# A change to a kernel

A Trainium2 kernel in raw Bass. Each change is traced through the code before it is run; then its result is given, and at the end why.

## The inputs

From the reference program:

~~~python
kernel_name = 'mk_lm_tower_d1_tok_ids1024_r4_fa41df'
~~~

The reference program's inputs, by name, type and shape:

~~~text
x: int32 [16, 256]
L0_tok_emb: float32 [8000, 256]
L0_tok_w_q: float32 [256, 256]
L0_tok_w_k: float32 [256, 256]
L0_tok_w_v: float32 [256, 256]
L0_tok_pos_enc: float32 [512, 256]
L0_attn_ln_w: float32 [256]
L0_attn_ln_b: float32 [256]
L0_attn_in_proj_w: float32 [1288, 256]
L0_attn_conv_w: float32 [768, 4]
L0_attn_conv_b: float32 [768]
L0_attn_dt_bias: float32 [8]
L0_attn_A_log: float32 [8]
L0_attn_D: float32 [8]
L0_attn_norm_w: float32 [512]
L0_attn_out_proj_w: float32 [256, 512]
L0_ffn_w_router: float32 [256, 8]
L0_ffn_w1: float32 [8, 256, 1024]
L0_ffn_w2: float32 [8, 1024, 256]
L0_ffn_bias: float32 [1, 1, 256]
~~~

## The kernel

This version passes the check below. Parts that the changes do not touch are left out, as marked.

~~~python
import concourse.bass as bass
from concourse import mybir
from contextlib import ExitStack
F32 = mybir.dt.float32
F32R = mybir.dt.float32r
BF16 = mybir.dt.bfloat16
I32 = mybir.dt.int32
U32 = mybir.dt.uint32
ALU = mybir.AluOpType
ACT = mybir.ActivationFunctionType
AX = mybir.AxisListType
P = 128
EPS = 1e-5
LOG_TERMS = [2 * c for c in (0.1401222997817208, 0.13999570405708373, 0.20010849539480854, 0.333332065661304)]
class Turn:
    def __init__(self, reg, shift=0):
        self.reg, self.shift = reg, shift
    def value(self, factor, rest):
        return self.reg * factor + (self.shift * factor + rest)
class Signal:
    def __init__(self, sem, steps=1, credit=0):
        self.sem, self.steps, self.credit = sem, steps, credit
    def __getitem__(self, p):
        return self.sem
    def now(self, r, p, step=None):
        step = self.steps if step is None else step
        return r.value(2 * self.steps, self.credit - 2 * self.steps + p * self.steps + step)
# ... lines 28 to 35 left out
    def now(self, r, p):
        return r.value(self.per_turn, self.credit)
# ... lines 38 to 40 left out
class Chain:
    def __init__(self, eng, sem, links, r=None, p=0, times=2):
        self.eng, self.sem, self.links, self.count = eng, sem, links, 0
        self.r, self.p, self.times = r, p, times
    def mark(self, ins):
        self.count += 1
        ins.then_inc(self.sem, 1)
        return self.count
    def wait(self, count=None):
        self.eng.wait_ge(self.sem, self.value(self.count if count is None else count))
# ... lines 51 to 54 left out
    def close(self):
        assert self.count == self.links, self.count
# ... lines 57 to 69 left out
def lm_block(nc, tokens, emb, w_qT, w_kT, w_v, pos_encT, ln_w, ln_b, in_wT, conv_w, conv_b, dt_bias, A_log,
# ... lines 71 to 73 left out
    VOCAB, DM = emb.shape
    KD = DM // P
    L = 2 * P
    NB = T // L
    PAIRS = NB // 2
    DI = out_wT.shape[0]
    NH = dt_bias.shape[1]
    HD = DI // NH
    KI = DI // P
    NS = P
    CC = DI + 2 * NS
    MC = CC // P
    TAPS = conv_w.shape[2]
    NE = w_router.shape[2]
    FF = w1.shape[1]
# ... lines 89 to 94 left out
    ROW = slots_dram.shape[1]
    C_W0, C_E0, C_TOK = DM, DM + 2, DM + 3
    assert (L, KD, MC, NS, TAPS) == (256, 2, 6, 128, 4) and NH * P == 1024 and NE == 8 and HD * NH == 4 * P
    FRONT_LINKS, BACK_LINKS, RESIDUAL_LINKS, ROUTING_LINKS, MOE_LINKS, N_EARLY, N_SMALL = 29, 4, 4, 14, 4, 2, 10
    with ExitStack() as ctx:
        def sb(name, shape, dt=F32, c=ctx):
            return c.enter_context(nc.sbuf_tensor(name, shape, dt))
        def sem(name):
            return ctx.enter_context(nc.semaphore(name))
# ... lines 104 to 107 left out
        ident = sb("ident", [P, P])
# ... lines 109 to 119 left out
        fb = lambda name, shape, dt=F32: sb(name, shape, dt, first)
# ... lines 121 to 144 left out
        dskip = fb("dskip", [P, NH])
# ... lines 146 to 155 left out
        def shared(later, *sooner):
            with ExitStack() as own:
                one = [sb(f"{later[0]}{p}", later[1], later[2], own) for p in range(2)]
            sets = [[fb(f"{name}{p}", shape) for name, shape in sooner] for p in range(2)]
# ... lines 160 to 166 left out
        xc = pair("xc", [P, MC, L])
        sz = pair("sz", [P, KD, DI])
        xs = pair("xs", [P, KD, DI])
        xdt = pair("xdt", [P, KD, DI])
        seg_hi, seg = shared(("seg_hi", [P, KD, NH, P], F32R), ("seg", [P, KD, NH, P]))
# ... lines 172 to 177 stand in the diff
        rows = pair("rows", [P, KD, ROW])
        v2T = pair("v2T", [P, KD, L])
        nmax = pair("nmax", [P, KD]); rsum = pair("rsum", [P, KD]); rinv = pair("rinv", [P, KD])
        stats = pair("stats", [P, KD, 6]); mv = pair("mv", [P, KD, 2])
        lnv = pair("lnv", [P, 2, KD]); lnr = pair("lnr", [P, 2, KD]); lnm = pair("lnm", [P, KD])
        hu_s = pair("hu_s", [P, KD]); shift = pair("shift", [P, 2, KD])
# ... lines 184 to 187 left out
        ea = pair("ea", [P, NH]); edec = pair("edec", [P, NH])
# ... lines 189 to 216 left out
        second.close()
        bank = [[ctx.enter_context(nc.psum_tensor(f"bank{p}{i}", [P, 512], F32)) for i in range(4)]
# ... lines 219 to 227 left out
        hold.counts = {nc.vector.engine: sem("dve_held"), nc.gpsimd.engine: sem("pool_held")}
        s_clamped = sem("s_clamped")
        s_below = sem("s_below")
        s_masks = sem("s_masks")
# ... lines 232 to 237 stand in the diff
        s_dump = sem("s_dump")
        idx_ready = signal("idx_ready", 1, 2)
        gathered = dma_signal("gathered", 16 * KD, 16 * KD)
        xT_psum = signal("xT_psum"); xT_ready = signal("xT_ready")
# ... lines 242 to 251 left out
        z_psum = signal("z_psum", 2); sz_ready = signal("sz_ready", 2)
        btg_psum = signal("btg_psum"); bs_ready = signal("bs_ready"); gm_ready = signal("gm_ready")
        xs_psum = signal("xs_psum", 2); xs_ready = signal("xs_ready", 2); xdt_ready = signal("xdt_ready", 2)
        seg_psum = signal("seg_psum", 4); decay_ready = signal("decay_ready", 4)
        edec_ready = signal("edec_ready"); xdec_ready = signal("xdec_ready")
        m_ready = [signal(f"m{c}_ready") for c in range(KD)]; skip_ready = signal("skip_ready", 2)
        yd_psum = signal("yd_psum", 2); yo_psum = signal("yo_psum")
        y_ready = signal("y_ready", 2); ss_ready = signal("ss_ready")
# ... lines 260 to 297 left out
        CHUNK = 2 * KD * FF // CHUNKS
# ... lines 299 to 302 left out
        def bc(ap, shape):
            return ap.to_broadcast(shape)
        GROUPS = (2, 0, 1)
        XBC_BANK, Z_BANK, SEG_BANK = (2, 0, 3), (2, 0), (1, 3, 0, 2)
# ... lines 307 to 313 stand in the diff
        x_bank = bank[1][0:2]
        y_bank = bank[1][2:4]
        block = ctx.enter_context(nc.Block(no_gpsimd_drain=True))
        @block.sync
        def _(sp):
# ... lines 319 to 327 left out
            small = [
                (lnw[:, :], ln_w), (lnb[:, :], ln_b), (alog[:, :], bc(A_log, [P, NH])), (nw[:, :], norm_w),
# ... lines 330 to 339 left out
            sp.dma_start(slots_dram.rearrange("(n p) c -> p n c", p=P),
                         zero_row[:, :].unsqueeze(1).to_broadcast([P, NSLOT // P, ROW])).then_inc(s_fill, 16)
            sp.dma_start(out[T:T + CAP, :].rearrange("(j p) n -> p j n", p=P),
                         zero_row[:, 0:DM].unsqueeze(1).to_broadcast([P, JS, DM])).then_inc(s_dump, 16)
# ... lines 344 to 390 left out
        def _(pool):
# ... lines 392 to 454 left out
            def norm_roots(r, p):
# ... lines 456 to 461 left out
                g.tensor_scalar(hu_s[p][:, :], lnr[p][:, 0, :], 1.0, 1.0, ALU.mult, ALU.add).then_inc(hu_coef[p], 1)
            def segment_inputs(r, p, c):
                pool.wait_ge(a_ready[p], a_ready.now(r, p))
                for part, a_part in ((seg_hi, a_hi), (seg_lo, a_lo)):
                    ins = g.tensor_tensor(part[p][:, c, :, :], bc(tri[:, :].unsqueeze(1), [P, NH, P]),
                                          bc(a_part[p][:, c, :].unsqueeze(2).bitcast(F32), [P, NH, P]), ALU.mult)
                ins.then_inc(seg_in[p], 1)
            def decayed_x(r, p):
                pool.wait_ge(edec_ready[p], edec_ready.now(r, p))
                pool.wait_ge(xdt_ready[p], xdt_ready.now(r, p, 1))
                g.tensor_tensor(xdec[p][:, :].rearrange("p (h d) -> p h d", h=NH),
                                xdt[p][:, 0, :].rearrange("p (h d) -> p h d", h=NH),
                                bc(edec[p][:, :].unsqueeze(2), [P, NH, HD]), ALU.mult).then_inc(xdec_ready[p], 1)
            def skip_x(r, p, c):
                pool.wait_ge(xs_ready[p], xs_ready.now(r, p, c + 1))
# ... lines 477 to 482 stand in the diff
            def second_root(r, p):
                pool.wait_ge(lv2_ready[p], lv2_ready.now(r, p))
                g.tensor_tensor(lr2[p][:, :], lv2[p][:, :], neg_half[:, 0:KD], ALU.pow).then_inc(lr2_ready[p], 1)
                pool.wait_ge(lr2_ready[p], lr2_ready.now(r, p))
                g.tensor_tensor(nm2[p][:, :], lm2[p][:, :], lr2[p][:, :], ALU.mult).then_inc(nm2_ready[p], 1)
            def with_bias(r, p):
                pool.wait_ge(hb_stored[p], hb_stored.before(r, p))
                pool.wait_ge(h2_ready[p], h2_ready.now(r, p))
                g.tensor_tensor(hb[p][:, :, :], h2[p][:, :, :], bc(bias_b[:, :].unsqueeze(1), [P, KD, DM]),
                                ALU.add).then_inc(hb_ready[p], 1)
            def describe_rows(t, p):
                hold(pool, tok_next[p], tok_next.now(t, p, 0))
                hold(pool, ohs_ready[p], ohs_ready.now(t, p))
                g.tensor_copy(rows[p][:, :, C_TOK].bitcast(I32), tok_iota[:, :])
                g.tensor_copy(rows[p][:, :, C_E0], topf[p][:, :, 0])
                g.tensor_tensor(rows[p][:, :, C_W0:C_W0 + 2], top[p][:, :, 0:2],
                                bc(linv[p][:, :].unsqueeze(2), [P, KD, 2]), ALU.mult).then_inc(row_info[p], 1)
                g.tensor_tensor(tok_iota[:, :], tok_iota[:, :], tok_step[:, :], ALU.add).then_inc(tok_next[p], 1)
            def scatter_rows(t, p):
# ... lines 502 to 504 left out
                for c in range(KD):
                    for k in range(2):
                        g.indirect_dma_start(
                            slots_dram, bass.IndirectOffsetOnAxis(ap=slot[p][:, 2 * c + k:2 * c + k + 1], axis=0),
                            rows[p][:, c, :], None, bounds_check=NSLOT - 1, oob_is_err=False)\
                            .then_inc(scattered[p], 16)
            def free_rows(t, p):
                pool.wait_ge(scattered[p], scattered.now(t, p))
                pool.sem_inc(rows_free[p], 1)
            def half(p, f, b, t, nf, final=False):
# ... lines 515 to 529 stand in the diff
                    scatter_rows(t, p)
                    return
                if b:
                    decayed_x(b, q)
                norm_roots(f, p)
# ... lines 535 to 542 stand in the diff
                    scale_w_out()
                if t:
# ... lines 545 to 550 stand in the diff
                if b:
                    gated_root(b, q)
                segment_inputs(f, p, 0)
                if t:
                    free_rows(t, p)
                    with_bias(t, p)
                if b:
                    second_root(b, q)
# ... lines 559 to 566 left out
            def add_rows(n, q, j):
                hold(pool, ye_ready, n * JS + (2 + j + 1 - JS))
                g.indirect_dma_start(out, bass.IndirectOffsetOnAxis(ap=tok_slot[q][:, j:j + 1], axis=0),
                                     ye[q][:, j, :], None, compute_op=ALU.add).then_inc(added, 16)
# ... lines 571 to 601 left out
        def _(act):
            sc = nc.scalar
            act.wait_ge(s_wqk, 1)
            sc.activation(wqk[:, :, :].rearrange("p k n -> p (k n)"), bank[0][0][:, :], ACT.Copy,
                          scale=float(DM) ** -0.5).then_inc(s_wqk, 1)
            def copy(dst, src, signal_, func=ACT.Copy, **kw):
                sc.activation(dst, src, func, **kw).then_inc(signal_, 1)
# ... lines 609 to 619 left out
            def normed(r, p):
                act.wait_ge(hu_coef[p], hu_coef.now(r, p))
                for c in range(KD):
                    ins = sc.activation(hn[p][:, c, :], bank[p][0][:, c * DM:(c + 1) * DM], ACT.Identity,
                                        scale=lnr[p][:, 1, c:c + 1], bias=shift[p][:, 1, c:c + 1])
                ins.then_inc(hn_ready[p], 1)
            def norm_2(t, p):
                act.wait_ge(nm2_ready[p], nm2_ready.now(t, p))
                act.wait_ge(rows_free[p], rows_free.before(t, p))
                for c in range(KD):
                    ins = sc.activation(rows[p][:, c, 0:DM], h2[p][:, c, :], ACT.Identity,
                                        scale=lr2[p][:, c:c + 1], bias=nm2[p][:, c:c + 1])
                ins.then_inc(v2_ready[p], 1)
            def residuals(r, p):
                for c in range(KD):
                    ins = sc.activation(hu[p][:, c, :], bank[p][0][:, c * DM:(c + 1) * DM], ACT.Identity,
                                        scale=hu_s[p][:, c:c + 1], bias=shift[p][:, 0, c:c + 1])
                ins.then_inc(hu_ready[p], 1)
            def mixer_input(r, p):
                act.wait_ge(hnT_psum[p], hnT_psum.now(r, p))
                for dst in (hT_hi, hT):
                    for k in range(KD):
                        ins = sc.activation(dst[p][:, k, :], bank[p][1][:, k * L:(k + 1) * L], ACT.Identity,
                                            scale=lnw[:, k:k + 1], bias=lnb[:, k:k + 1])
# ... lines 644 to 649 left out
            def last_tap(r, p, i):
                j = GROUPS[i]
                act.wait_ge(xbc_psum[p], xbc_psum.now(r, p, i + 1))
                for h in range(2):
                    m = 2 * j + h
                    ins = sc.activation(xc[p][:, m, :], bank[p][XBC_BANK[i]][:, h * L:(h + 1) * L], ACT.Identity,
                                        scale=cw[:, m, TAPS - 1:TAPS], bias=cb[:, m:m + 1])
                ins.then_inc(tap_ready[p], 1)
            def silu_conv(r, p, i):
                j = GROUPS[i]
                act.wait_ge(conv_done[p], conv_done.now(r, p, i + 1))
                both = flat(xc[p][:, 2 * j:2 * j + 2, :])
                copy(both, both, xc_ready[p], ACT.Silu)
# ... lines 663 to 665 left out
            def state_copy(r, p):
                act.wait_ge(btg_psum[p], btg_psum.now(r, p))
                sc.activation(across[p][:, :], bank[1 - p][3][:, 0:P], ACT.Copy)
                copy(ea[p][:, :], bank[1 - p][3][:, 3 * P:3 * P + NH], bs_ready[p])
            def carry_exp(r, p):
                act.wait_ge(bs_ready[p], bs_ready.now(r, p))
                sc.activation(ea[p][:, :], ea[p][:, :], ACT.Exp)
            def state_inputs(r, p):
                act.wait_ge(btg_psum[p], btg_psum.now(r, p))
                sc.activation(across[p][:, :], bank[p][3][:, 0:P], ACT.Copy)
                copy(ea[p][:, :], bank[p][3][:, 3 * P:3 * P + NH], bs_ready[p], ACT.Exp)
            def decay(r, p, i):
                act.wait_ge(seg_psum[p], seg_psum.now(r, p, i + 1))
                c, half_ = i // 2, i % 2
                copy(seg[p][:, c, 4 * half_:4 * half_ + 4, :].rearrange("p h l -> p (h l)"),
                     bank[p][SEG_BANK[i]][:, :], decay_ready[p], ACT.Exp)
# ... lines 682 to 690 stand in the diff
            def square(r, p, c):
                act.wait_ge(y_ready[p], y_ready.now(r, p, c + 1))
                ins = sc.activation(sz[p][:, c, :], y[p][:, c, :], ACT.Square, accum_out=ss[p][:, c:c + 1])
                if c == KD - 1:
                    ins.then_inc(ss_ready[p], 1)
            def squares(r, p):
                act.wait_ge(y_ready[p], y_ready.now(r, p))
                for c in range(KD):
                    square(r, p, c)
            def transposed_y(r, p, c):
                act.wait_ge(yT_psum[p], yT_psum.now(r, p, c + 1))
                copy(flat(yT[p][:, c, :, :]), bank[p][YT_BANK[c]][:, :], yT_ready[p])
            def transposed_rows(t, p):
                act.wait_ge(v2T_psum[p], v2T_psum.now(t, p))
                copy(flat(v2T[p][:, :, :]), bank[p][2][:, :], v2T_ready[p])
            def router_exp(t, p):
                act.wait_ge(lg_ready[p], lg_ready.now(t, p))
                copy(flat(le[p][:, :, :]), flat(lg[p][:, :, :]), le_ready[p], ACT.Exp)
            def half(p, f, b, t, nf, final=False):
                q = 1 - p
                if b and not f:
                    silu_conv(b, q, 0)
# ... lines 713 to 734 stand in the diff
                    silu_conv(b, q, 0)
                if f:
                    query_side(f, p)
                if b:
                    silu_conv(b, q, 1)
                    silu_z(b, q, 0)
                    silu_z(b, q, 1)
                    silu_conv(b, q, 2)
                if f:
                    score_exps(f, p)
                if f and not b:
                    act.wait_ge(s_small, 16 * N_SMALL)
                    sc.activation(neg_a[:, :], alog[:, :], ACT.Exp).then_inc(s_nega, 1)
# ... lines 748 to 793 left out
            def experts(r, last):
                for g in range(2 * NG):
# ... lines 796 to 805 left out
                    if last and g == 2 * NG - 2:
                        for j in (2, 3):
                            act.wait_ge(ye_ready, 2 + JS * (NE - 1) + j)
                            act.wait_ge(y_psum, Y0 + JS * (NE - 1) + j + 1)
                            sc.activation(ye[1][:, j, :], y_bank[j % 2][:, 0:DM], ACT.Copy,
                                          scale=w_slot[1][:, j:j + 1]).then_inc(ye_ready, 1)
# ... lines 812 to 814 left out
            sc.activation(xe_hi[0][:, 1, :], x_bank[1][:, :], ACT.Copy).then_inc(first_high, 1)
            run_experts(sc.Fori, experts)
        @block.vector
        def _(dve):
# ... lines 819 to 826 left out
            prep.wait()
            prep.mark(vc.tensor_tensor(tok_neg[:, :], tok_neg[:, :], tok_all[:, 0:N_TILES], ALU.add))
            prep.wait()
# ... lines 830 to 835 left out
            def embedded(r, p):
                dve.wait_ge(xT_psum[p], xT_psum.now(r, p))
                vc.scalar_tensor_tensor(out=flat(xT[p][:, :, :]), in0=bank[p][3][:, :], scalar=float(DM) ** 0.5,
                                        in1=flat(posT[:, :, :]), op0=ALU.mult, op1=ALU.add).then_inc(xT_ready[p], 1)
            dve.wait_ge(s_early, 16 * N_EARLY)
            embedded(Turn(1), 0)
            def half(p, f, b, t, nf, final=False):
                front = Chain(dve, front_chain, FRONT_LINKS, f, p)
                back = Chain(dve, back_chain, BACK_LINKS, b, 1 - p)
                routing = Chain(dve, routing_chain, ROUTING_LINKS, t, p)
                def norm_stats(ch, p, src, st6, mean_var):
                    for c in range(KD):
                        last = ch.mark(vc.bn_stats(st6[:, c, :], src[:, c, :]))
                    hold(dve, ch.sem, ch.value(last))
                    for c in range(KD):
                        last = ch.mark(vc.bn_aggr(mean_var[:, c, :], st6[:, c, :]))
                    ch.wait()
# ... lines 853 to 856 left out
                def scale_v(r, p):
                    dve.wait_ge(probs_ready[p], probs_ready.now(r, p))
                    front.mark(vc.reciprocal(rinv[p][:, :], rsum[p][:, :]))
                    front.wait()
                    dve.wait_ge(v_psum[p], v_psum.now(r, p))
                    vc.tensor_tensor(v[p][:, :, :], bank[p][2][:, :].rearrange("p (c d) -> p c d", c=KD),
                                     bc(rinv[p][:, :].unsqueeze(2), [P, KD, DM]), ALU.mult).then_inc(v_ready[p], 1)
# ... lines 864 to 874 left out
                def dt_in(r, p):
                    dve.wait_ge(dt_psum[p], dt_psum.now(r, p))
                    vc.tensor_tensor(dty[p][:, :, :], bank[p][1][:, 0:KD * NH].rearrange("p (c h) -> p c h", c=KD),
                                     bc(dtb[:, :].unsqueeze(1), [P, KD, NH]), ALU.add).then_inc(dty_ready[p], 1)
                def softplus(r, p, n):
# ... lines 880 to 884 left out
                    elif n <= terms + 8:
                        front.wait(softplus.last)
# ... lines 887 to 913 left out
                def conv(r, p, i):
# ... lines 915 to 917 left out
                    for back in range(1, TAPS):
                        for h in range(2):
                            m = 2 * j + h
                            if done[h]:
                                front.wait(done[h])
# ... lines 923 to 941 left out
                def mask_scores(r, p, where):
                    dve.wait_ge(bs_ready[p], bs_ready.now(r, p))
                    vc.tensor_tensor(gm[p][:, :, :], bank[where][3][:, P:3 * P].rearrange("p (c l) -> p c l", c=KD),
                                     bc(tri[:, :].unsqueeze(1), [P, KD, P]), ALU.mult).then_inc(gm_ready[p], 1)
                def times_dt_early(r, p, c):
                    dve.wait_ge(xs_psum[p], xs_psum.now(r, p, c + 1))
                    vc.tensor_tensor(heads(xdt[p][:, c, :]), heads(bank[(p, 1 - p)[c]][2][:, :]),
                                     bc(dt_[p][:, c, :].unsqueeze(2), [P, NH, HD]), ALU.mult).then_inc(xdt_ready[p], 1)
                def times_dt(r, p, c):
                    dve.wait_ge(xs_ready[p], xs_ready.now(r, p, c + 1))
                    vc.tensor_tensor(heads(xdt[p][:, c, :]), heads(bank[p][XS_BANK[c]][:, :]),
                                     bc(dt_[p][:, c, :].unsqueeze(2), [P, NH, HD]), ALU.mult).then_inc(xdt_ready[p], 1)
                def decay_scores(r, p, c):
                    dve.wait_ge(decay_ready[p], decay_ready.now(r, p, 2 * c + 2))
                    dve.wait_ge(edec_ready[p], edec_ready.now(r, p))
                    dve.wait_ge(gm_ready[p], gm_ready.now(r, p))
                    vc.tensor_tensor(seg[p][:, c, :, :], seg[p][:, c, :, :], bc(gm[p][:, c, :].unsqueeze(1), [P, NH, P]),
                                     ALU.mult).then_inc(m_ready[c][p], 1)
                def gated(r, p, c, last):
                    dve.wait_ge(sz_ready[p], sz_ready.now(r, p, c + 1))
                    back.wait(last)
                    vc.tensor_tensor(y[p][:, c, :], y[p][:, c, :], sz[p][:, c, :], ALU.mult).then_inc(y_ready[p], 1)
                def first_y(r, p):
                    dve.wait_ge(yd_psum[p], yd_psum.now(r, p, 1))
                    dve.wait_ge(skip_ready[p], skip_ready.now(r, p, 1))
                    own = back.mark(vc.tensor_tensor(y[p][:, 0, :], bank[p][YD_BANK[0]][:, :], xs[p][:, 0, :], ALU.add))
                    gated(r, p, 0, own)
                def carried_y(r, p):
                    dve.wait_ge(yo_psum[p], yo_psum.now(r, p))
                    carried_y.last = back.mark(vc.tensor_tensor(heads(y[p][:, 1, :]), heads(bank[p][3][:, :]),
                                                                bc(ea[p][:, :].unsqueeze(2), [P, NH, HD]), ALU.mult))
                def second_y(r, p):
                    back.wait(carried_y.last)
                    dve.wait_ge(skip_ready[p], skip_ready.now(r, p, 2))
                    back.mark(vc.tensor_tensor(y[p][:, 1, :], y[p][:, 1, :], xs[p][:, 1, :], ALU.add))
                    back.wait()
# ... lines 978 to 983 stand in the diff
                        .then_inc(msq_ready[p], 1)
                def residual_sum(r, p, where):
                    dve.wait_ge(out_psum[p], out_psum.now(r, p))
                    dve.wait_ge(rms_ready[p], rms_ready.now(r, p))
                    dve.wait_ge(hu_ready[p], hu_ready.now(r, p))
                    for c in range(KD):
                        ins = vc.scalar_tensor_tensor(out=h2[p][:, c, :], in0=bank[where][0][:, c * DM:(c + 1) * DM],
                                                      scalar=rms[p][:, c:c + 1], in1=hu[p][:, c, :],
                                                      op0=ALU.mult, op1=ALU.add)
                    ins.then_inc(h2_ready[p], 1)
                def residual_norm(r, p):
                    own = Chain(dve, residual_chain, RESIDUAL_LINKS, r, p)
                    hold(dve, h2_ready[p], h2_ready.now(r, p))
                    norm_stats(own, p, h2[p], stats2[p], mv2[p])
                    vc.tensor_scalar(lm2[p][:, :], mv2[p][:, :, 0], -1.0, None, ALU.mult)
                    vc.tensor_scalar(lv2[p][:, :], mv2[p][:, :, 1], EPS, None, ALU.add).then_inc(lv2_ready[p], 1)
                    own.close()
                def residual(r, p, where):
                    residual_sum(r, p, where)
                    residual_norm(r, p)
                def router_in(t, p):
# ... lines 1005 to 1007 left out
                    routing.wait()
                    vc.tensor_tensor(lg[p][:, :, :], logits, bc(lmax[p][:, :].unsqueeze(2), [P, KD, NE]), ALU.add)\
                        .then_inc(lg_ready[p], 1)
                def router_top(t, p):
                    dve.wait_ge(le_ready[p], le_ready.now(t, p))
                    summed = routing.mark(vc.tensor_reduce(lsum[p][:, :], le[p][:, :, :], AX.X, ALU.add))
                    for c in range(KD):
                        last = routing.mark(vc.max(top[p][:, c, :], le[p][:, c, :]))
                    routing.wait(summed)
                    routing.mark(vc.reciprocal(linv[p][:, :], lsum[p][:, :]))
                    hold(dve, routing.sem, routing.value(last))
                    for c in range(KD):
                        routing.mark(vc.max_index(topi[p][:, c, :], top[p][:, c, :], le[p][:, c, :]))
                    routing.wait()
                    routing.mark(vc.tensor_copy(topf[p][:, :, :], topi[p][:, :, 0:2]))
                    routing.wait()
# ... lines 1024 to 1026 left out
                    routing.wait()
                    vc.tensor_tensor(ohs[p][:, :, :], oh[p][:, :, 0, :], oh[p][:, :, 1, :], ALU.add)\
                        .then_inc(ohs_ready[p], 1)
                def slots_of(t, p):
                    dve.wait_ge(pos_psum[p], pos_psum.now(t, p))
                    dve.wait_ge(slot_ready[p], slot_ready.before(t, p))
                    vc.tensor_tensor(ohp[p][:, :, :, :], oh[p][:, :, :, :],
                                     bc(bank[p][3][:, CHOICES:CHOICES + KD * NE].rearrange("p (c e) -> p c e", c=KD)
                                        .unsqueeze(2), [P, KD, 2, NE]), ALU.mult).then_inc(pos_taken[p], 1)
# ... lines 1036 to 1038 left out
                    routing.wait(summed)
# ... lines 1040 to 1042 left out
                    routing.wait(kept)
# ... lines 1044 to 1046 left out
                    routing.wait(placed)
                    vc.tensor_scalar(slot[p][:, :], sl[p][:, :], float(NSLOT), None, ALU.add).then_inc(slot_ready[p], 1)
                def describe_rows(t, p):
                    dve.wait_ge(tok_next[1 - p], tok_next.now(t, 1 - p))
                    dve.wait_ge(ohs_ready[p], ohs_ready.now(t, p))
                    vc.tensor_copy(rows[p][:, :, C_TOK].bitcast(I32), tok_iota[:, :])
                    vc.tensor_copy(rows[p][:, :, C_E0], topf[p][:, :, 0])
                    vc.tensor_tensor(rows[p][:, :, C_W0:C_W0 + 2], top[p][:, :, 0:2],
                                     bc(linv[p][:, :].unsqueeze(2), [P, KD, 2]), ALU.mult).then_inc(row_info[p], 1)
                def with_bias(r, p):
                    dve.wait_ge(hb_stored[p], hb_stored.before(r, p))
                    vc.tensor_tensor(hb[p][:, :, :], h2[p][:, :, :], bc(bias_b[:, :].unsqueeze(1), [P, KD, DM]),
                                     ALU.add).then_inc(hb_ready[p], 1)
                def count_choices(p):
                    for c in range(KD):
                        routing.mark(vc.tensor_tensor(oh_sum[:, :], oh_sum[:, :], ohs[p][:, c, :], ALU.add))
# ... lines 1063 to 1087 stand in the diff
                    query_max(f, p)
                if b:
                    mask_scores(b, q, q)
                if f:
                    scale_v(f, p)
                if b:
                    times_dt(b, q, 0)
                    decay_scores(b, q, 0)
                if f:
                    norm_1(f, p)
                if f and not b:
                    dve.wait_ge(s_small, 16 * N_SMALL)
                    dve.wait_ge(s_nega, 1)
                    prep.mark(vc.tensor_scalar(neg_a[:, :], neg_a[:, :], -1.0, None, ALU.mult))
                    prep.wait()
# ... lines 1103 to 1151 left out
            prep.wait()
            for m in range(CHUNKS // 2):
                dve.wait_ge(w_high, m + 1)
                at = slice(m * CHUNK, (m + 1) * CHUNK)
# ... lines 1156 to 1161 left out
            def experts(r, last):
                def slot_infos(e, q):
# ... lines 1164 to 1169 left out
                    ch.wait()
                    ch.mark(vc.tensor_tensor(wd[q][:, :], wd[q][:, :], is_first[q][:, :], ALU.mult))
                    ch.wait()
# ... lines 1173 to 1176 left out
                    ch.wait()
# ... lines 1178 to 1243 left out
        def _(pe):
            te = nc.tensor
            def keep_clock(spare, times):
                for _ in range(times):
                    te.matmul(bank[spare][1][:, 0:P], ident[:, :], ident[:, :], start=True, stop=True)
# ... lines 1249 to 1264 left out
            def half(p, f, b, t, nf, final=False):
# ... lines 1266 to 1334 left out
                def state_inputs(r, p, where):
# ... lines 1336 to 1339 left out
                    te.matmul(bank[where][3][:, 0:P], xc[p][:, KI, 0:P], xc[p][:, KI + 1, P:2 * P], start=True, stop=True)
                    for c in range(KD):
                        te.matmul(bank[where][3][:, (c + 1) * P:(c + 2) * P], xc[p][:, KI, c * P:(c + 1) * P],
                                  xc[p][:, KI + 1, c * P:(c + 1) * P], start=True, stop=True)
                    te.matmul(bank[where][3][:, 3 * P:3 * P + NH], tri[:, :], a_[p][:, 1, :], start=True, stop=True)\
                        .then_inc(btg_psum[p], 1)
                def segment_sums(r, p, i):
                    c, half = i // 2, i % 2
                    pe.wait_ge(seg_in[p], seg_in.now(r, p, c + 1))
                    if i == 1:
                        pe.wait_ge(conv_done[p], conv_done.now(r, p, 3))
                        pe.wait_ge(bs_ready[p], bs_ready.now(r, p))
                        pe.wait_ge(gm_ready[p], gm_ready.now(r, p))
# ... lines 1353 to 1359 stand in the diff
                                        part[p][:, c, 4 * half:4 * half + 4, :].rearrange("p h l -> p (h l)"),
                                        start=part is seg_hi, stop=part is seg_lo)
                    ins.then_inc(seg_psum[p], 1)
                def x_to_rows(r, p, c, where=None):
                    if c == 0:
                        pe.wait_ge(sz_ready[p], sz_ready.now(r, p, 1))
                        pe.wait_ge(xc_ready[p], xc_ready.now(r, p))
                    elif where is None:
                        pe.wait_ge(decay_ready[p], decay_ready.now(r, p, 1))
                    transposes(p if where is None else where, XS_BANK[c] if where is None else 2, [xc[p][:, m, c * P:(c + 1) * P] for m in range(KI)])\
                        .then_inc(xs_psum[p], 1)
                def across_chunks(r, p):
                    pe.wait_ge(decay_ready[p], decay_ready.now(r, p, 2))
                    pe.wait_ge(bs_ready[p], bs_ready.now(r, p))
                    pe.wait_ge(xdec_ready[p], xdec_ready.now(r, p))
                    te.matmul(bank[p][3][:, :], across[p][:, :], xdec[p][:, :], start=True, stop=True)\
                        .then_inc(yo_psum[p], 1)
# ... lines 1377 to 1400 stand in the diff
                    for c in range(KD):
                        project_rows(r, p, c, p)
                def to_v2T(t, p):
                    pe.wait_ge(v2_ready[p], v2_ready.now(t, p))
                    if f:
                        pe.wait_ge(v_ready[p], v_ready.now(f, p))
                    transposes(p, 2, [rows[p][:, c, k * P:(k + 1) * P] for k in range(KD) for c in range(KD)])\
                        .then_inc(v2T_psum[p], 1)
                def route(t, p):
                    pe.wait_ge(v2T_ready[p], v2T_ready.now(t, p))
                    for c in range(KD):
                        for k in range(KD):
                            ins = te.matmul(bank[p][3][:, c * NE:(c + 1) * NE], v2T[p][:, k, c * P:(c + 1) * P],
                                            wr[:, k, :], start=(k == 0), stop=(k == KD - 1))
                    ins.then_inc(logit_psum[p], 1)
                def choices_before(t, p):
                    pe.wait_ge(ohs_ready[p], ohs_ready.now(t, p))
                    for c in range(KD):
                        dst = bank[p][3][:, CHOICES + c * NE:CHOICES + (c + 1) * NE]
                        te.matmul(dst, before_b[:, :], ohs[p][:, c, :], start=True, stop=False)
                        for cc in range(c):
                            te.matmul(dst, ones_b[:, :], ohs[p][:, cc, :], start=False, stop=False)
                        ins = te.matmul(dst, ones_b[:, :], oh_sum[:, :], start=False, stop=True)
                    ins.then_inc(pos_psum[p], 1)
                q = 1 - p
                if b and not f:
# ... lines 1427 to 1451 stand in the diff
                    keep_clock(p, LAST["v2T"])
                    to_v2T(t, p)
                    choices_before(t, q)
                    keep_clock(p, LAST["route"])
                    route(t, p)
                    keep_clock(p, LAST["choices"])
                    choices_before(t, p)
                    return
                if not b:
                    keep_clock(q, FILL["t"])
# ... lines 1462 to 1482 left out
                if t:
                    to_v2T(t, p)
                if b:
                    x_to_rows(b, q, 1)
# ... lines 1487 to 1489 left out
                if b:
                    segment_sums(b, q, 3)
                    across_chunks(b, q)
                    own_chunk(b, q, 0)
                if not b:
                    keep_clock(q, FILL["hT"])
                if f:
                    to_hT(f, p)
                if b:
# ... lines 1499 to 1510 stand in the diff
                        pe.wait_ge(yT_ready[q], yT_ready.now(b, q, 1))
                    to_xT(nf, q)
                if f:
                    project_channels(f, p, 1)
                if b:
# ... lines 1516 to 1522 stand in the diff
            pe.wait_ge(s_wqk, 2)
            pe.wait_ge(s_early, 16 * N_EARLY)
            pe.wait_ge(s_below, 1)
            run_batches(te.Fori, half, PAIRS)
            keep_clock(0, 38)
            pe.wait_ge(part_done, 1)
            pe.sem_inc(y_psum, Y0)
            def three(out_, hi, lo, rhi, rlo, first_, last_):
                te.matmul(out_, hi, rhi, start=first_, stop=False)
                te.matmul(out_, hi, rlo, start=False, stop=False)
                return te.matmul(out_, lo, rhi, start=False, stop=last_)
            def experts(r, last):
                def turn_x(g):
                    q, half_ = g // NG % 2, g % NG
                    loaded = xe_loaded[half_]
                    pe.wait_ge(loaded[q], loaded.now(Turn(r, g // (2 * NG)), q))
# ... lines 1539 to 1544 left out
                def first_product(g):
# ... lines 1546 to 1548 left out
                    for m in range(KF):
                        i = KF * g + m
                        pe.wait_ge(hhi_ready, r * PER_TURN + (i + 1 - PER_TURN))
                        for k in range(KD):
                            at = slice(k * FF + m * P, k * FF + (m + 1) * P)
# ... lines 1554 to 1556 left out
                def second_product(g):
                    q = g // NG
                    pe.wait_ge(w2_split, r * 2 + (q - 1))
                    for j in range(4):
                        pe.wait_ge(ye_ready, r * (2 * JS) + (4 * g + j + 1 - 2 * JS))
                        for m in range(KF):
                            if j == 0:
                                pe.wait_ge(hlo_ready, r * PER_TURN + (2 + KF * g + m + 1 - PER_TURN))
                            at = slice(m * DM, (m + 1) * DM)
# ... lines 1566 to 1628 left out
~~~

## The check

Each version is built for the chip and then run in the instruction-level simulator with its race detector on. The run must end, and the outputs must be finite and agree with the reference within bounds. A version can fail by a data race, a semaphore race, a deadlock, NaN or inf, wrong values, a read of memory that it has not written, or a refusal by the build. The simulator fills memory that was never written with NaN and refuses most reads of bytes that still belong to an earlier tile.

## Change 1, to the kernel above

~~~diff
--- before.py
+++ after.py
@@ -172,6 +172,7 @@
         seg_lo, y, yT = shared(("seg_lo", [P, KD, NH, P], F32R), ("y", [P, KD, DI]), ("yT", [P, KD, KI, P]))
         gm = pair("gm", [P, KD, P])
         across = pair("across", [P, P])
+        skip_diag = fb("skip_diag", [P, KI, P])
         xdec = pair("xdec", [P, DI])
         h2 = pair("h2", [P, KD, DM])
         hb = pair("hb", [P, KD, DM])
@@ -232,6 +233,7 @@
         s_mask0 = sem("s_mask0")
         s_prep = sem("s_prep")
         s_nega = sem("s_nega")
+        s_diag = sem("s_diag")
         s_wqk = sem("s_wqk")
         s_template = sem("s_template")
         s_fill = sem("s_fill")
@@ -307,7 +309,7 @@
         CHOICES = KD * NE
         XS_BANK, YD_BANK, YT_BANK = (2, 1), (1, 0), (3, 1)
         FILL = dict(t=4, scores=4, attend=5, hT=18, dt=8)
-        DRAIN = dict(state=2, out=2)
+        DRAIN = dict(rows=2, seg2=3, state=1)
         LAST = dict(v2T=10, route=2, choices=9)
         PER_TURN = 2 * NG * KF
         h_bank = bank[0]
@@ -477,6 +479,11 @@
                 g.tensor_tensor(xs[p][:, c, :].rearrange("p (h d) -> p h d", h=NH),
                                 xs[p][:, c, :].rearrange("p (h d) -> p h d", h=NH),
                                 bc(dskip[:, :].unsqueeze(2), [P, NH, HD]), ALU.mult).then_inc(skip_ready[p], 1)
+            def skip_matrices():
+                g.tensor_tensor(skip_diag[:, :, :].rearrange("p m (j d) -> p m j d", j=2),
+                                bc(ident[:, :].rearrange("p (j d) -> p j d", j=2).unsqueeze(1), [P, KI, 2, HD]),
+                                bc(dskip[:, :].rearrange("p (m j) -> p m j", j=2).unsqueeze(3), [P, KI, 2, HD]),
+                                ALU.mult).then_inc(s_diag, 1)
             def gated_root(r, p):
                 pool.wait_ge(msq_ready[p], msq_ready.now(r, p))
                 g.tensor_tensor(rms[p][:, :], msq[p][:, :], neg_half[:, 0:KD], ALU.pow).then_inc(rms_ready[p], 1)
@@ -515,15 +522,9 @@
                 q = 1 - p
                 if not f:
                     if b:
-                        decayed_x(b, q)
-                        gated_root(t, p)
-                        pool.wait_ge(m_ready[KD - 1][q], m_ready[KD - 1].now(b, q))
-                        skip_x(b, q, 0)
-                        skip_x(b, q, 1)
-                        pool.wait_ge(y_ready[q], y_ready.now(b, q))
-                        with_bias(Turn(b.reg, b.shift - 1), q)
                         second_root(t, p)
                         gated_root(b, q)
+                        with_bias(Turn(b.reg, b.shift - 1), q)
                         with_bias(t, p)
                         second_root(b, q)
                         describe_rows(t, p)
@@ -535,8 +536,11 @@
                 if not b:
                     low_half(1)
                 if b:
+                    pool.wait_ge(m_ready[KD - 1][q], m_ready[KD - 1].now(b, q))
                     skip_x(b, q, 0)
                     skip_x(b, q, 1)
+                if b and not t:
+                    skip_matrices()
                 if not final:
                     gather_next(f, p)
                 if not b:
@@ -545,6 +549,7 @@
                     describe_rows(t, p)
                     scatter_rows(t, p)
                 if not nf:
+                    gated_root(b, q)
                     segment_inputs(f, p, 0)
                     free_rows(t, p)
                     return
@@ -682,9 +687,13 @@
             def end_decay(r, p):
                 act.wait_ge(decay_ready[p], decay_ready.now(r, p, 2))
                 copy(edec[p][:, :], seg[p][:, 0, :, P - 1], edec_ready[p])
-            def late_rows(r, p, c):
-                act.wait_ge(xdt_ready[p], xdt_ready.now(r, p, c + 1))
-                copy(xs[p][:, c, :], bank[(p, 1 - p)[c]][2][:, :], xs_ready[p])
+            def decayed_x(r, p):
+                act.wait_ge(edec_ready[p], edec_ready.now(r, p))
+                act.wait_ge(xdt_ready[p], xdt_ready.now(r, p, 1))
+                for h in range(NH):
+                    at = slice(h * HD, (h + 1) * HD)
+                    ins = sc.activation(xdec[p][:, at], xdt[p][:, 0, at], ACT.Copy, scale=edec[p][:, h:h + 1])
+                ins.then_inc(xdec_ready[p], 1)
             def x_rows(r, p, c):
                 act.wait_ge(xs_psum[p], xs_psum.now(r, p, c + 1))
                 copy(xs[p][:, c, :], bank[p][XS_BANK[c]][:, :], xs_ready[p])
@@ -713,22 +722,21 @@
                     silu_conv(b, q, 1)
                     silu_z(b, q, 0)
                     silu_z(b, q, 1)
+                    silu_conv(b, q, 2)
                     state_copy(b, q)
-                    silu_conv(b, q, 2)
                     decay(b, q, 0)
                     decay(b, q, 1)
                     end_decay(b, q)
-                    late_rows(b, q, 0)
+                    decayed_x(b, q)
                     carry_exp(b, q)
                     decay(b, q, 2)
                     decay(b, q, 3)
-                    late_rows(b, q, 1)
+                    norm_2(t, p)
                     square(b, q, 0)
                     transposed_y(b, q, 0)
                     square(b, q, 1)
+                    transposed_rows(t, p)
                     transposed_y(b, q, 1)
-                    norm_2(t, p)
-                    transposed_rows(t, p)
                     router_exp(t, p)
                     return
                 if b:
@@ -978,6 +986,15 @@
                     dve.wait_ge(yd_psum[p], yd_psum.now(r, p))
                     own = back.mark(vc.tensor_tensor(y[p][:, 1, :], bank[p][YD_BANK[1]][:, :], y[p][:, 1, :], ALU.add))
                     gated(r, p, 1, own)
+                def last_y(r, p):
+                    dve.wait_ge(yd_psum[p], yd_psum.now(r, p, 1))
+                    dve.wait_ge(sz_ready[p], sz_ready.now(r, p))
+                    vc.tensor_tensor(y[p][:, 0, :], bank[p][YD_BANK[0]][:, :], sz[p][:, 0, :], ALU.mult)\
+                        .then_inc(y_ready[p], 1)
+                    back.wait(carried_y.last)
+                    dve.wait_ge(yd_psum[p], yd_psum.now(r, p))
+                    own = back.mark(vc.tensor_tensor(y[p][:, 1, :], bank[1 - p][3][:, :], y[p][:, 1, :], ALU.add))
+                    gated(r, p, 1, own)
                 def mean_square(r, p):
                     dve.wait_ge(ss_ready[p], ss_ready.now(r, p))
                     vc.tensor_scalar(msq[p][:, :], ss[p][:, :], 1.0 / DI, EPS, ALU.mult, ALU.add)\
@@ -1063,25 +1080,22 @@
                         routing.wait()
                 q = 1 - p
                 if b and not f:
+                    residual(t, p, p)
                     mask_scores(b, q, p)
                     segment_inputs(b, q, seg_hi, a_hi)
                     times_dt_early(b, q, 0)
                     segment_inputs(b, q, seg_lo, a_lo)
+                    decay_scores(b, q, 0)
                     times_dt_early(b, q, 1)
-                    decay_scores(b, q, 0)
                     decay_scores(b, q, 1)
-                    residual_sum(t, p, p)
                     carried_y(b, q)
-                    first_y(b, q)
-                    second_y(b, q)
-                    residual_norm(t, p)
+                    last_y(b, q)
                     mean_square(b, q)
                     residual(b, q, p)
                     router_in(t, p)
                     router_top(t, p)
                     slots_of(t, p)
                     count_choices(p)
-                    back.close()
                     routing.close()
                     return
                 if f:
@@ -1353,7 +1367,8 @@
                     if i == 2:
                         pe.wait_ge(sz_ready[p], sz_ready.now(r, p, 2))
                     if i == 3:
-                        pe.wait_ge(xs_ready[p], xs_ready.now(r, p, 1))
+                        if f:
+                            pe.wait_ge(xs_ready[p], xs_ready.now(r, p, 1))
                         pe.wait_ge(xdt_ready[p], xdt_ready.now(r, p, 1))
                     for part in (seg_hi, seg_lo):
                         ins = te.matmul(bank[p][SEG_BANK[i]][:, :], below_r[:, :],
@@ -1377,24 +1392,40 @@
                 def own_chunk(r, p, c):
                     pe.wait_ge(m_ready[c][p], m_ready[c].now(r, p))
                     if c == 0:
-                        if f:
-                            pe.wait_ge(xs_ready[p], xs_ready.now(r, p, 2))
+                        pe.wait_ge(xs_ready[p], xs_ready.now(r, p, 2))
                         pe.wait_ge(xdt_ready[p], xdt_ready.now(r, p, 2))
                     for h in range(NH):
                         ins = te.matmul(bank[p][YD_BANK[c]][:, h * HD:(h + 1) * HD], seg[p][:, c, h, :],
                                         xdt[p][:, c, h * HD:(h + 1) * HD], start=True, stop=True)
                     ins.then_inc(yd_psum[p], 1)
+                def skips(r, p, c):
+                    if c == 0:
+                        pe.wait_ge(decay_ready[p], decay_ready.now(r, p, 1))
+                    else:
+                        pe.wait_ge(s_diag, 1)
+                        pe.wait_ge(bs_ready[p], bs_ready.now(r, p))
+                        pe.wait_ge(gm_ready[p], gm_ready.now(r, p))
+                    for m in range(KI):
+                        te.matmul((bank[p][YD_BANK[0]], bank[1 - p][3])[c][:, m * P:(m + 1) * P], xc[p][:, m, c * P:(c + 1) * P],
+                                  skip_diag[:, m, :], start=(m == 0), stop=False)
+                def own_on_skips(r, p, c):
+                    pe.wait_ge(m_ready[c][p], m_ready[c].now(r, p))
+                    pe.wait_ge(xdt_ready[p], xdt_ready.now(r, p, c + 1))
+                    for h in range(NH):
+                        ins = te.matmul((bank[p][YD_BANK[0]], bank[1 - p][3])[c][:, h * HD:(h + 1) * HD], seg[p][:, c, h, :],
+                                        xdt[p][:, c, h * HD:(h + 1) * HD], start=False, stop=(h == NH - 1))
+                    ins.then_inc(yd_psum[p], 1)
                 def to_yT(r, p, c):
                     pe.wait_ge(y_ready[p], y_ready.now(r, p, c + 1))
                     transposes(p, YT_BANK[c], [y[p][:, c, k * P:(k + 1) * P] for k in range(KI)])\
                         .then_inc(yT_psum[p], 1)
-                def project_rows(r, p, c, where):
+                def project_rows(r, p, c, where, ks=range(KI)):
                     pe.wait_ge(w_out_ready, 1)
                     pe.wait_ge(yT_ready[p], yT_ready.now(r, p, c + 1))
-                    for k in range(KI):
+                    for k in ks:
                         ins = te.matmul(bank[where][0][:, c * DM:(c + 1) * DM], yT[p][:, c, k, :], w_out[:, k, :],
                                         start=(k == 0), stop=(k == KI - 1))
-                    if c == KD - 1:
+                    if c == KD - 1 and ks[-1] == KI - 1:
                         ins.then_inc(out_psum[p], 1)
                 def project_out(r, p):
                     pe.wait_ge(yT_ready[p], yT_ready.now(r, p))
@@ -1427,25 +1458,27 @@
                     project_z(b, q, 0)
                     project_z(b, q, 1)
                     state_inputs(b, q, p)
-                    project_rows(t, p, 0, p)
+                    keep_clock(p, DRAIN["rows"])
                     x_to_rows(b, q, 0)
                     segment_sums(b, q, 0)
+                    x_to_rows(b, q, 1, p)
                     segment_sums(b, q, 1)
-                    x_to_rows(b, q, 1, p)
-                    project_rows(t, p, 1, p)
+                    skips(b, q, 1)
+                    skips(b, q, 0)
+                    keep_clock(p, DRAIN["seg2"])
                     segment_sums(b, q, 2)
                     segment_sums(b, q, 3)
                     keep_clock(p, DRAIN["state"])
                     across_chunks(b, q)
-                    own_chunk(b, q, 0)
-                    own_chunk(b, q, 1)
+                    own_on_skips(b, q, 0)
+                    own_on_skips(b, q, 1)
                     to_yT(b, q, 0)
+                    to_v2T(t, p)
                     pe.wait_ge(h2_ready[p], h2_ready.now(t, p))
-                    project_rows(b, q, 0, p)
+                    project_rows(b, q, 0, p, range(KI // 2))
                     to_yT(b, q, 1)
-                    keep_clock(p, DRAIN["out"])
+                    project_rows(b, q, 0, p, range(KI // 2, KI))
                     project_rows(b, q, 1, p)
-                    to_v2T(t, p)
                     route(t, p)
                     return
                 if not f:
@@ -1499,12 +1532,13 @@
                     own_chunk(b, q, 1)
                 if t:
                     choices_before(t, p)
-                if b:
-                    to_yT(b, q, 0)
                 if not b:
                     keep_clock(q, FILL["dt"])
                 if f:
                     project_dt(f, p)
+                if b:
+                    to_yT(b, q, 0)
+                if f:
                     project_channels(f, p, 0)
                 if nf:
                     if b:
@@ -1516,7 +1550,7 @@
                     to_yT(b, q, 1)
                 if f:
                     project_channels(f, p, 2)
-                if b and nf:
+                if b:
                     project_out(b, q)
             to_xT(Turn(1), 0)
             keep_clock(1, 2)
~~~

### Trace

1. Hunks in order.
- New SBUF `skip_diag` [P, KI, P] fp32 (2048 bytes per partition), semaphore `s_diag`, new `DRAIN` counts.
- Pool: new `skip_matrices`. In the half without `f`, `decayed_x`, `skip_x` and `gated_root(t, p)` go, and `with_bias` of the older batch moves behind `gated_root(b, q)`. In the halves with `f`, a wait on `m_ready[1]` precedes `skip_x`. `gated_root(b, q)` is added when `nf` is empty.
- ACT: `late_rows` becomes `decayed_x` (xdec); the drain half is reordered.
- DVE: new `last_y`. Drain half: `residual(t, p, p)` comes first, `back.close()` goes.
- PE: new `skips` and `own_on_skips` in banks [q][1] and [p][3]. `project_rows` takes `ks`, `project_out` now runs in the last `f` half, and `to_yT(b, q, 0)` moves behind `project_dt`.

2. `skip_diag`: HD = 64, NH = 8, KI = 4. Output [P,4,2,64]; `ident` is viewed as [P,1,2,64] and `dskip` as [P,4,2,1], so column 64j+d of block m gets D[2m+j] on the diagonal. This is correct for channel m*128+64j+d. All operands are fp32 SBUF, legal for GpSimd. It is called once, in the half with `b and not t`, and increments `s_diag`. PE waits `s_diag, 1` in `skips(…, 1)`, issued before `skips(…, 0)`. The bytes are written before they are read.

3. Does accumulation on skips hold? m=0 has start=True and clears the bits of the bank. m=1..3 with start=False find clear bits and overwrite, as the Trainium skill's PSUM page states. Then `own_on_skips` adds with start=False. In between PE writes [q][0] and [q][2] (SEG_BANK 2 and 3), [q][3] (`across_chunks`) and [p][1] (`keep_clock`). None is [q][1] or [p][3], so the bits stay set.

4. Bank reuse in the drain. [q][1] held segment sums 0, and `skips` waits `decay_ready` 1. [p][3] held the state products, and `skips` waits `bs_ready` and `gm_ready`. [q][2] is reused by segment sums 3 after `xdt_ready` 1; its other reader, `late_rows`, is gone. [p][2] is reused by `to_v2T` after `own_on_skips(…, 1)` waited `xdt_ready` 2. `to_yT(…, 1)` writes [q][1] after y_ready 2. `route` writes [p][3] after the same wait, and `last_y` has read it by then. All are closed.

5. `to_yT(b, q, 0)` writes [q][3], which `carried_y` reads. The first operation of `last_y` increments `y_ready` without waiting for the `back` chain. DVE is strict FIFO in the skill, and the code relies on a later increment covering earlier instructions of the same engine elsewhere (`state_copy`: only the second copy increments). This closes on that basis.

6. Is `ea` exponentiated before `carried_y`? `carry_exp` precedes `decay(…, 2)` and `decay(…, 3)` on ACT. `decay_scores(b, q, 1)` waits `decay_ready` 4 and precedes `carried_y` on DVE. Ordered.

7. ACT `decayed_x` waits `edec_ready` and `xdt_ready` 1. DVE gives the latter in `times_dt_early(…, 0)`, ahead of `decay_scores(…, 0)`. No cycle. A pointer scale with ACT.Copy is the form `ye` uses.

8. `back` chain in the drain: marks 1 (`carried_y`) and 2 (`own`), waits for 1 and 2. Only the assertion of 4 would fail, and `back.close()` was removed. Consistent within this half.

9. rms for t: `gated_root(b, q)` in the last `f` half supplies what `gated_root(t, p)` supplied. `out_psum` for t comes from `project_out(b, q)` in that half, into the same bank [p][0]. `project_rows(b, q, 0, p, …)` waits `h2_ready[p]` first, and the c=0 group is split over k=0,1 and k=2,3 with only bank [q][1] written between. `out_psum` is incremented once, at c=1.

10. The extra Pool wait on `m_ready[1]` before `skip_x` would be a cycle only if DVE ran `first_y` ahead of `decay_scores(…, 1)`. That order lies in left-out lines. The same holds for `to_yT` behind `project_dt` against ACT's order.

11. Pool drain order, old: `with_bias(Turn(b.reg, b.shift - 1), q)`, `second_root(t, p)`, `gated_root(b, q)`. New: `second_root(t, p)`, `gated_root(b, q)`, `with_bias(Turn(b.reg, b.shift - 1), q)`. Which data does that call read? The turn is one before b in set q, so with batches …, N-2 (set q), N-1 = t (set p), N = b (set q), it reads `h2[q]` of batch N-2. The last `f` half returned on `not nf` before its own `with_bias(t, p)`, so this read is still owed in the drain.

12. Who overwrites `h2[q]`? DVE `residual(b, q, p)` calls `residual_sum`, which writes `h2[p][:, c, :]` with its p = q. Its waits are `out_psum`, `rms_ready` and `hu_ready`, nothing on `hb_ready`. `rms_ready[q]` for b is incremented by `gated_root(b, q)`. In the old order that increment followed the `with_bias` read on Pool, so `rms_ready` ordered read before write. Now it precedes the read.

13. Could another wait restore the order? `out_psum[q]` comes from PE `project_rows(b, q, 1, p)`, behind `yT_ready[q]` (ACT, from y), `w_out_ready` and `h2_ready[p]`; none needs a Pool instruction after `gated_root`. `hu_ready[q]` is an ACT increment from the front stage. DVE's own preceding step, `mean_square(b, q)`, feeds `gated_root` and waits only `ss_ready`. `hb_ready` is waited by no printed DVE line. After the `pow` completes, DVE writing `h2[q]` and Pool reading it for `hb[q]` [P, 2, 256] are unordered, and the two become ready close together. `with_bias`'s own wait, `h2_ready.now` of batch N-2, was met long before and holds nothing back.

14. Weighing. The skip products, bank reuse and chain counts close. The hidden orders of step 10 are possible deadlocks, but no printed line shows one. The `h2[q]` write-after-read pair is unordered on every schedule, so the race detector is expected to report DVE's `residual_sum(b, q, p)` against Pool's delayed `with_bias`. If the timing were lucky the values could even be right, but the missing order remains.

Verdict before the run: it fails with a data race (chance of passing: 8 in 100).

### Result

The version failed with a data race.

~~~text
RaceCondition: Single-core race (core 0)
WRITE(h21) without proper synchronization with prior op READ(h21) which is Pool instruction #406, but this WRITE is only synchronized with Pool instructions through #405.
Prior Instruction I-626 :  PL TensorTensor wait:S[h2_ready]>=16 out=[dt.float32@hb1_set:[[512, 128], [1, 512]]] in=[dt.float32@h21_set:[[512, 128], [1, 512]], dt.float32@bias_b_set:[[256, 128], [0, 2], [1, 256]]] op=AluOpType.add  update:S[hb_ready]++1
Current Instruction I-3039 : DVE TensorScalarPtr wait:S[hu_ready]>=16 out=[dt.float32@h21_set:[[512, 128], [1, 256]]] in=[dt.float32@bank00_set:[[512, 128], [1, 256]], dt.float32@rms1_set:[[2, 128], [1, 1]], dt.float32@hu1_set:[[512, 128], [1, 256]]] op0=AluOpType.mult reverse0=False op1=AluOpType.add reverse1=False apply_transpose=False is_tensor_scalar_addr=False is_scalar_tensor_tensor=True is_tensor_tensor_scan=False negate_second_output=False 
~~~

## Trying a fix

Steps 11 to 13 found it: Pool I-626, instruction #406, is the delayed `with_bias` reading `h21`; DVE I-3039 is `residual_sum(b, q, p)` writing it, covered only through #405, the `pow` of `gated_root(b, q)`. The read must precede that `pow`.

~~~diff
--- before.py
+++ after.py
@@ -524,6 +524,6 @@
                     if b:
                         second_root(t, p)
+                        with_bias(Turn(b.reg, b.shift - 1), q)
                         gated_root(b, q)
-                        with_bias(Turn(b.reg, b.shift - 1), q)
                         with_bias(t, p)
                         second_root(b, q)
~~~

The read of `h2[q]` becomes the Pool instruction before the `pow`, so the `rms_ready` wait in `residual_sum` covers it, as before the change. `second_root(t, p)` stays first, and no count changes. The moved call waits for an older store and an old `h2_ready`, so a cycle is unlikely. A later fault, such as wrong sums from the skip products or an unordered bank in the drain, could still have been hidden. Chance of passing: 86 in 100.

The patched version passed the check.

The pass confirms that `with_bias` issued before `gated_root(b, q)` gives the DVE write its order; the patched version was not run on a chip. The patch cures the fault with one moved line and adds no wait. It gives up the change's placing of the `pow` ahead of that addition, so the `pow` again stands behind it and its `hb_stored` wait. The rest of the drain order is kept.

## Why change 1 failed

The rule comes from the code and the message: a semaphore covers Pool work only up to the instruction that increments it. Before the change the read stood ahead of the `rms_ready` increment on the same queue, and that alone protected `h2[q]`. The Trainium skill's architecture page calls unsynchronised concurrent access to the same memory a real hazard, so a chip could store a mixed `hb`; whether its timing would show this was not tested.

The trace in hindsight. Steps 11 to 13 decided it, and they hold. Step 10 rested on left-out lines; the patched version keeps the `m_ready` wait before `skip_x` and `to_yT` behind `project_dt` and passes, so neither deadlocks in the simulator. That pass also supports steps 3 to 9 there, including the skip products in banks [q][1] and [p][3], the split `project_rows` and the two `back` marks. Step 13's remark that both accesses "become ready close together" was a guess about timing that the finding did not need.

To carry over. When an instruction that signals another engine is moved ahead of a read or a write on its own queue, check whether a wait on that signal was the only thing that ordered this access before another engine's conflicting access to the same bytes, above all in a drain half that finishes work owed by an earlier half.
